# Attention operand packing: a second q/k pack buffer in retired prologue memory, whole-batch packing DMAs, and a new DRAM layout for the key parts

A Trainium2 kernel in raw Bass, reviewed for correctness before it was run.

## The reference

~~~python
import numpy as np
import jax
import jax.numpy as jnp
def _softmax(x, axis=-1):
    return jax.nn.softmax(x, axis=axis)
def _gelu(x):
    return jax.nn.gelu(x, approximate=True)
def _silu(x):
    return jax.nn.silu(x)
def _sigmoid(x):
    return jax.nn.sigmoid(x)
def _layernorm(x, axis=-1, eps=1e-05):
    m = jnp.mean(x, axis=axis, keepdims=True)
    v = jnp.var(x, axis=axis, keepdims=True)
    return (x - m) / jnp.sqrt(v + eps)
def _scatter_add(tgt, idx, src, axis=0):
    return tgt.at[idx].add(src)
def _segment_sum(src, seg, n):
    return jax.ops.segment_sum(src, seg, n)
kernel_name = 'mk_prb_d1_jaxref_r8_34d001'
def setup_inputs(seed: int=0):
    np.random.seed(seed)
    _w = jnp.asarray
    def _L0_attn_setup():
        import jax, jax.numpy as jnp
        import numpy as np
        B, T, D = (1, 256, 512)
        H, G = (32, 8)
        HD = D // H
        REP = H // G
        KV_DIM = 2 * HD * G
        key = jax.random.key(seed)
        k0, k1, k2, k3 = jax.random.split(key, 4)
        x = jax.random.normal(k0, (B, T, D), dtype=jnp.float32)
        Wq = jax.random.normal(k1, (D, D), dtype=jnp.float32) * 0.02
        Wkv = jax.random.normal(k2, (D, KV_DIM), dtype=jnp.float32) * 0.02
        Wo = jax.random.normal(k3, (D, D), dtype=jnp.float32) * 0.02
        bo = jnp.zeros((D,), dtype=jnp.float32)
        return {'x': x, 'Wq': Wq, 'Wkv': Wkv, 'Wo': Wo, 'bo': bo}
    _L0_attn_in = _L0_attn_setup()
    def _L0_ffn_setup():
        import jax, jax.numpy as jnp
        import numpy as np
        H = 512
        I = 256
        E = 16
        TOPK = 4
        SI = 256
        key = jax.random.key(seed)
        ks = jax.random.split(key, 9)
        s = 0.02
        return {'hidden_states': jax.random.normal(ks[0], (2, 256, H), dtype=jnp.float32), 'gate_w': jax.random.normal(ks[1], (E, H), dtype=jnp.float32) * s, 'bias': jnp.zeros((E,), dtype=jnp.float32), 'Wg': jax.random.normal(ks[2], (E, I, H), dtype=jnp.float32) * s, 'Wu': jax.random.normal(ks[3], (E, I, H), dtype=jnp.float32) * s, 'Wd': jax.random.normal(ks[4], (E, H, I), dtype=jnp.float32) * s, 'Sg': jax.random.normal(ks[5], (SI, H), dtype=jnp.float32) * s, 'Su': jax.random.normal(ks[6], (SI, H), dtype=jnp.float32) * s, 'Sd': jax.random.normal(ks[7], (H, SI), dtype=jnp.float32) * s}
    _L0_ffn_in = _L0_ffn_setup()
    _d = {'L0_attn_x': _L0_attn_in['x'], 'L0_attn_Wq': _L0_attn_in['Wq'], 'L0_attn_Wkv': _L0_attn_in['Wkv'], 'L0_attn_Wo': _L0_attn_in['Wo'], 'L0_attn_bo': _L0_attn_in['bo'], 'L0_ffn_gate_w': _L0_ffn_in['gate_w'], 'L0_ffn_bias': _L0_ffn_in['bias'], 'L0_ffn_Wg': _L0_ffn_in['Wg'], 'L0_ffn_Wu': _L0_ffn_in['Wu'], 'L0_ffn_Wd': _L0_ffn_in['Wd'], 'L0_ffn_Sg': _L0_ffn_in['Sg'], 'L0_ffn_Su': _L0_ffn_in['Su'], 'L0_ffn_Sd': _L0_ffn_in['Sd']}
    _x0 = _d['L0_attn_x']
    _d['L0_attn_x'] = jax.random.normal(jax.random.fold_in(jax.random.key(seed), 1), (4, 256, 512), dtype=_x0.dtype)
    del _x0
    return _d
def reference(L0_attn_x, L0_attn_Wq, L0_attn_Wkv, L0_attn_Wo, L0_attn_bo, L0_ffn_gate_w, L0_ffn_bias, L0_ffn_Wg, L0_ffn_Wu, L0_ffn_Wd, L0_ffn_Sg, L0_ffn_Su, L0_ffn_Sd):
    def _L0_attn_ref(x, Wq, Wkv, Wo, bo):
        import jax, jax.numpy as jnp
        import numpy as np
        B, T, D = (1, 256, 512)
        H, G = (32, 8)
        HD = D // H
        REP = H // G
        KV_DIM = 2 * HD * G
        b, t, d = x.shape
        q = jnp.dot(x, Wq).reshape(b, t, H, HD).transpose(0, 2, 1, 3)
        kv = jnp.dot(x, Wkv).reshape(b, t, G, 2, HD).transpose(2, 3, 0, 1, 4)
        k, v = (kv[:, 0], kv[:, 1])
        k = jnp.broadcast_to(k[:, :, None], (G, b, REP, t, HD)).reshape(b, H, t, HD)
        v = jnp.broadcast_to(v[:, :, None], (G, b, REP, t, HD)).reshape(b, H, t, HD)
        scores = jnp.einsum('bhqd,bhkd->bhqk', q, k)
        causal = jnp.triu(jnp.ones((t, t), dtype=bool), 1)
        scores = jnp.where(causal[None, None], -jnp.inf, scores)
        weights = jax.nn.softmax(scores * (1.0 / HD ** 0.5), axis=-1)
        ctx = jnp.einsum('bhqk,bhkd->bhqd', weights, v)
        ctx = ctx.transpose(0, 2, 1, 3).reshape(b, t, d)
        return jnp.dot(ctx, Wo) + bo
    def _L0_ffn_ref(hidden_states, gate_w, bias, Wg, Wu, Wd, Sg, Su, Sd):
        import jax, jax.numpy as jnp
        import numpy as np
        H = 512
        I = 256
        E = 16
        TOPK = 4
        SI = 256
        orig_shape = hidden_states.shape
        x = hidden_states.reshape(-1, orig_shape[-1])
        scores = jax.nn.sigmoid(x @ gate_w.T) + bias
        topk_w, topk_idx = jax.lax.top_k(scores, TOPK)
        topk_w = topk_w / (jnp.sum(topk_w, axis=-1, keepdims=True) + 1e-20)
        cw = jnp.sum(jax.nn.one_hot(topk_idx, E, dtype=x.dtype) * topk_w[..., None], axis=1)
        g = jnp.einsum('th,eih->eti', x, Wg)
        u = jnp.einsum('th,eih->eti', x, Wu)
        z = jax.nn.silu(g) * u
        zw = z * cw.T[:, :, None]
        out = jnp.einsum('eti,ehi->th', zw, Wd)
        out = out + jax.nn.silu(x @ Sg.T) * (x @ Su.T) @ Sd.T
        return out.reshape(orig_shape)
    x = L0_attn_x
    xn = _layernorm(x, axis=-1)
    x = x + _L0_attn_ref(xn, L0_attn_Wq, L0_attn_Wkv, L0_attn_Wo, L0_attn_bo) + _L0_ffn_ref(xn, L0_ffn_gate_w, L0_ffn_bias, L0_ffn_Wg, L0_ffn_Wu, L0_ffn_Wd, L0_ffn_Sg, L0_ffn_Su, L0_ffn_Sd)
    return x
_drawn_inputs = setup_inputs
def setup_inputs(seed=0):
    import zlib
    import numpy as np
    out = dict(_drawn_inputs(seed))
    spreads = {'L0_attn_bo': (0.0, 0.1), 'L0_ffn_bias': (0.0, 0.53)}
    factors = {'L0_attn_Wq': 8.0,
     'L0_ffn_gate_w': 4.329,
     'L0_ffn_Wg': 3.313,
     'L0_ffn_Wu': 3.262,
     'L0_ffn_Wd': 3.241}
    for name, (base, spread) in spreads.items():
        noise = np.random.default_rng([zlib.crc32(name.encode()), seed]).standard_normal(out[name].shape)
        drawn = base * np.exp(spread * noise) if base else spread * noise
        out[name] = jnp.asarray(drawn.astype(out[name].dtype))
    for name, factor in factors.items():
        out[name] = (out[name] * factor).astype(out[name].dtype)
    return out
~~~

## The kernel before

This version passed the check below.

Parts that the change does not touch are left out, as marked.

~~~python
from contextlib import ExitStack
import concourse.bass as bass
from concourse import mybir
F32 = mybir.dt.float32
F32R = mybir.dt.float32r
BF16 = mybir.dt.bfloat16
F16 = mybir.dt.float16
I32 = mybir.dt.int32
ALU = mybir.AluOpType
ACT = mybir.ActivationFunctionType
AX = mybir.AxisListType
P = 128
B, T, D = 4, 256, 512
NTOK = B * T
NT = NTOK // P
KD = D // P
H, G = 32, 8
HD = D // H
REP = H // G
QT = T // P
NE, TOPK, FI = 16, 4, 256
FK = FI // P
NSLOT = (TOPK * NTOK + (NE - TOPK) + NE * (P - 1)) // P
BESIDE = ((0, 1), (2,), (3,), (4, 5), (6,), (7, 8), (9,), (10, 11))
SPS = sum(len(s) for s in BESIDE)
assert B * SPS == NSLOT + 1 and SPS % 2 == 0
NCOL = 1 + NSLOT
WCOLS = KD * 2 * FI + FK * D
GUC = KD * 2 * FI
PARTS = (slice(0, GUC), slice(GUC, WCOLS))
HALVES = (slice(0, GUC // 2), slice(GUC // 2, GUC))
STEPS = HALVES + PARTS[1:]
VG = G * HD + NE
TERMS = ((0, 0), (1, 0), (2, 0), (0, 1), (1, 1), (0, 2))
QROWS = len(TERMS) * HD
MROWS = 2
VCOL = 3 * HD + 1
QF = H * HD // P
UNITS = 2 + 2 * B
EARLY = 4
SCALE = HD ** -0.5
BIG = 1.0e30
EPS = 1e-5
class Steps:
    def __init__(self, eng, sem):
        self.eng, self.sem, self.n = eng, sem, 0
    def did(self, instruction):
        instruction.then_inc(self.sem, 1)
        self.n += 1
    def wait(self):
        self.eng.wait_ge(self.sem, self.n)
def block_program(nc, x, wqk, wvg, wo, bo, ebias, wexp, out):
    xn_rows = nc.dram_tensor("xn_rows", [NTOK + P, D], F32, kind="Internal").ap()
    q_parts = nc.dram_tensor("q_parts", [B, HD, 3, H, T], BF16, kind="Internal").ap()
    k_parts = nc.dram_tensor("k_parts", [3, G, HD, NTOK], BF16, kind="Internal").ap()
    ctx = ExitStack()
    with ctx:
        def sb(name, shape, dt):
            return ctx.enter_context(nc.sbuf_tensor(name, shape, dt))
        def sem(name):
            return ctx.enter_context(nc.semaphore(name))
        xn = sb("xn", [P, NT, D], F32)
        xT = sb("xT", [P, KD, NTOK], F32)
        wraw = sb("wraw", [P, 2, WCOLS], F32)
        wsplit = sb("wsplit", [P, 2, 2, WCOLS], F32R)
        wqk_sb = sb("wqk_sb", [P, KD, (H + G) * HD], F32)
        wo_sb = sb("wo_sb", [P, KD, D], F32)
        bo_sb = sb("bo_sb", [P, D], F32)
# ... lines 69 to 135 left out
        def as_bf16(a, cols):
            return a.bitcast(BF16)[:, 0:cols]
        at_row = as_bf16(xflat[:, 2048:4096], 4096).rearrange("p (k t n) -> p k t n", k=TOPK, t=NT)
        at_col = as_bf16(xg[:, :, :].rearrange("p a d -> p (a d)"), 1536).rearrange("p (k t n) -> p k t n", k=TOPK, t=NT)
        col_token = as_bf16(xflat[:, 256:1792], 3072).rearrange("p (k t c n) -> p k t c n", k=TOPK, t=NT, n=NCOL)
        col_gate = (wo_sb[:, 0:3, :].rearrange("p k n -> p (k n)").bitcast(BF16)
                    .rearrange("p (k t c n) -> p k t c n", k=TOPK, t=NT, n=NCOL))
        col_gate3 = (plo[:, :, :].rearrange("p a n -> p (a n)").bitcast(BF16)[:, 1152:2688]
                     .rearrange("p (k t n) -> p k t n", k=TOPK, t=NT))
        psum = ctx.enter_context(nc.psum_tensor("psum", [P, 8, 512], F32))
        def bank(i, cols=512):
            return psum[:, i, 0:cols]
        def sems(names):
            return [sem(n) for n in names.split()]
        (const_ready, sqrt_in, sqrt_done, dve_step, pool_step, xn_ready, xnT_ps, xnT_sb, exp_table, vg_ps, vg_done,
         rexp_done, mask_ready, ranks_ps, slots_known, rows_set, cols_set, tokens_set, gates_set, table_ps, tab_ready,
         v_ready) = sems(
            "const_ready sqrt_in sqrt_done dve_step pool_step xn_ready xnT_ps xnT_sb exp_table vg_ps vg_done "
            "rexp_done mask_ready ranks_ps slots_known rows_set cols_set tokens_set gates_set table_ps tab_ready v_ready")
        (xt_ps, xt_high, xt_sb, gu_ps, th_done, z_done, zt_ps, zt_high, zt_sb, dn_ps, y_sb, shared_done,
         xs_high, xs_low, ws_high, ws_low, *w_ready_high_low) = sems(
            "xt_ps xt_high xt_sb gu_ps th_done z_done zt_ps zt_high zt_sb dn_ps y_sb shared_done "
            "xs_high xs_low ws_high ws_low gu_ready down_ready gu_high down_high gu_low down_low")
        w_ready, w_high, w_low = (w_ready_high_low[i:i + 2] for i in (0, 2, 4))
        (proj_ps, hi_done, rem_done, mid_done, lo_done, ones_set, max_ps, negm_done, negm_split, nmT_ps, nmT_sb, nm_in, st_ps, exp_done, masked,
         hi16_done, lo16_done, pv_ps, csum_done, ctx_done, ct_ps, ct_sb, wo_ps, att_sb, att_out) = sems(
            "proj_ps hi_done rem_done mid_done lo_done ones_set max_ps negm_done negm_split nmT_ps nmT_sb nm_in st_ps exp_done masked "
            "hi16_done lo16_done pv_ps csum_done ctx_done ct_ps ct_sb wo_ps att_sb att_out")
        wvg_in, wqk_in, wo_in, small_in = sems("wvg_in wqk_in wo_in small_in")
        x_in = [sem(f"x_in{i}") for i in range(4)]
        we_in = [[sem(f"{part}_in{i}") for i in range(2)] for part in ("gu", "down")]
        base_in = [sem(f"base_in{i}") for i in range(2)]
        stored = [sem(f"stored{i}") for i in range(2)]
        xg_in = [sem(f"xg_in{i}") for i in range(2)]
        y_out = [sem(f"y_out{i}") for i in range(2)]
        xn_stored = [sem(f"xn_stored{i}") for i in range(2)]
        parts_out = [sem(f"parts_out{i}") for i in range(2)]
        packed = [sem(f"packed{i}") for i in range(2)]
        def arrivals(e):
            return e // 2 + 1 + e % 2
        HALF_PACK = 6 * 16
        def unit_parts(u):
            return slice(2 * (u % 2), 2 * (u % 2) + 2)
        def units_out(u):
            return 16 if u < 2 else 16 + 32 * (u // 2)
        def unit_bank(u):
            return min(u, 3)
        U1 = NT + 1
        GU, XT, DN, PV = 5, 6, 7, 4
        ZB, NM = 3, PV
        WO = (PV, 3)
        TRB = (0, 1, GU, XT)
        block = ctx.enter_context(nc.Block())
        def pack_half(eng, half, b):
            heads = slice(H // 2 * half, H // 2 * (half + 1))
            groups = slice(G // 2 * half, G // 2 * (half + 1))
            for part, (first, terms) in enumerate(((0, 3), (3, 2), (5, 1))):
                rows = slice(HD * first, HD * (first + terms))
                eng.dma_start(q_pack[rows, heads, :].rearrange("r h t -> r (h t)"),
                              q_parts[b, :, 0:terms, heads, :].rearrange("r c h t -> r c (h t)")).then_inc(packed[half], 16)
                eng.dma_start(k_pack[rows, groups, :].rearrange("r c t -> r (c t)"),
                              k_parts[part, 2 * b + half, :, :].rearrange("r (a n) -> r a n", a=1)
                              .broadcast_to([HD, terms, NTOK])).then_inc(packed[half], 16)
        def q_rows(b, f):
            return q_parts[b, :, :, P // HD * f:P // HD * (f + 1), :].rearrange("r c h t -> h r c t")
        @block.sync
        def _(sp):
            for i in range(4):
                sp.dma_start(xn[:, 2 * i:2 * i + 2, :],
                             x[2 * i * P:(2 * i + 2) * P, :].rearrange("(t p) d -> p t d", p=P)).then_inc(x_in[i], 16)
            sp.dma_start(wvg_sb[:, :, :], wvg).then_inc(wvg_in, 16)
            sp.dma_start(ebias_sb[:, :], ebias.rearrange("(a n) -> a n", a=1).broadcast_to([P, NE])).then_inc(small_in, 16)
            sp.dma_start(bo_sb[:, :], bo.rearrange("(a n) -> a n", a=1).broadcast_to([P, D])).then_inc(small_in, 16)
            sp.dma_start(wqk_sb[:, :, :], wqk).then_inc(wqk_in, 16)
            def load_base(t):
                sp.dma_start(base[:, t % 2, :], x[t * P:(t + 1) * P, :]).then_inc(base_in[t % 2], 16)
            for part, cols in enumerate(PARTS):
                sp.dma_start(wraw[:, 1, cols], wexp[NE, :, cols]).then_inc(we_in[part][1], 16)
            for t in range(NT):
                sp.wait_ge(xn_ready, t + 1)
                sp.dma_start(xn_rows[t * P:(t + 1) * P, :], xn[:, t, :]).then_inc(xn_stored[t // 4], 16)
            load_base(0)
            load_base(1)
            def store_unit(u):
                sp.wait_ge(lo_done, u + 1)
                if u < 2:
                    sp.dma_start(k_parts[:, :, :, 2 * T * u:2 * T * (u + 1)].rearrange("c g r t -> (g r) c t"),
                                 parts[:, :, unit_parts(u), :].rearrange("p c f t -> p c (f t)")).then_inc(parts_out[u % 2], 16)
                else:
                    b, half = divmod(u - 2, 2)
                    for i in range(2):
                        sp.dma_start(q_rows(b, 2 * half + i), parts[:, :, 2 * (u % 2) + i, :]).then_inc(parts_out[u % 2], 16)
            for u in range(EARLY):
                store_unit(u)
            sp.wait_ge(parts_out[1], units_out(1))
            sp.wait_ge(parts_out[0], units_out(2))
            sp.wait_ge(ones_set, 1)
            pack_half(sp, 0, 0)
            sp.wait_ge(parts_out[1], units_out(3))
            pack_half(sp, 1, 0)
            for part, cols in enumerate(PARTS):
                sp.dma_start(wraw[:, 0, cols], wexp[0, :, cols]).then_inc(we_in[part][0], 16)
            sp.wait_ge(ws_low, len(STEPS))
            for part, cols in enumerate(PARTS):
                sp.dma_start(wraw[:, 1, cols], wexp[1, :, cols]).then_inc(we_in[part][1], 16)
            for t in range(NT):
                if EARLY + t < UNITS:
# ... lines 243 to 247 left out
                if t < 2:
                    sp.wait_ge(we_in[t][0], 16)
                    sp.sem_inc(w_ready[t], 1)
            def announce(part, e):
                sp.wait_ge(we_in[part][e % 2], 16 * arrivals(e))
                sp.sem_inc(w_ready[part], 1)
            def load(part, e):
                sp.wait_ge(w_low[part], (2 - part) * (e - 1))
                sp.dma_start(wraw[:, e % 2, PARTS[part]], wexp[e, :, PARTS[part]]).then_inc(we_in[part][e % 2], 16)
            sp.wait_ge(table_ps, 2)
            sp.dma_start(wo_sb[:, :, :], wo).then_inc(wo_in, 16)
            announce(0, 1)
            for e in range(2, NE):
                load(0, e)
                if e > 2:
                    announce(1, e - 2)
                announce(0, e)
                if e > 2:
                    load(1, e - 1)
# ... lines 267 to 270 left out
        def _(pool):
# ... lines 272 to 303 left out
            pool.sem_inc(const_ready, 1)
            pool.wait_ge(small_in, 32)
            half_rows = NTOK + P // 2
            pool.dma_start(out[NTOK:half_rows, :], bo_sb[0:P // 2, :]).then_inc(y_out[0], 16)
            pool.dma_start(out[half_rows:NTOK + P, :], bo_sb[P // 2:P, :]).then_inc(y_out[1], 16)
            pool.dma_start(xn_rows[NTOK:NTOK + P, :], bo_sb[:, :]).then_inc(att_out, 16)
            def third_part(u):
                pool.wait_ge(mid_done, u + 1)
                nc.gpsimd.tensor_tensor(parts[:, 2, unit_parts(u), :].rearrange("p f t -> p (f t)"), rest[u % 2],
                                        parts[:, 1, unit_parts(u), :].rearrange("p f t -> p (f t)"),
# ... lines 314 to 316 left out
            for k in range(TOPK):
                if k % 2 == 0:
                    third_part(EARLY + k // 2)
                pool.wait_ge(cols_set, k + 1)
                for c in range(2):
                    nc.gpsimd.tensor_tensor(col_token[:, k, :, c], at_col[:, k],
                                            token_b[:, c, :].rearrange("p (t a) -> p t a", a=1).broadcast_to([P, NT, NCOL]),
                                            ALU.mult).then_inc(tokens_set, 1)
            for k in range(TOPK):
                if k == 2:
                    third_part(EARLY + 2)
                for c in range(3):
                    nc.gpsimd.tensor_tensor(col_gate3[:, k] if c == 2 else col_gate[:, k, :, c], at_col[:, k],
                                            gate3[:, c, :, k:k + 1].broadcast_to([P, NT, NCOL]), ALU.mult).then_inc(gates_set, 1)
            for u in range(EARLY + 3, UNITS):
                third_part(u)
            pool.wait_ge(att_out, 16)
            pool.wait_ge(gates_set, 3 * TOPK)
            pool.wait_ge(tab_ready, 1)
            for each in xn_stored:
                pool.wait_ge(each, 8 * NT)
            def rows_of(s):
                return bass.IndirectOffsetOnAxis(ap=tab[:, s + 1, 0:1].bitcast(I32), axis=0)
            def gather(s, par, free):
                if free is not None:
                    pool.wait_ge(xt_ps, free)
                nc.gpsimd.indirect_dma_start(out=xg[:, par, :], out_offset=None, in_=xn_rows,
                                             in_offset=rows_of(s)).then_inc(xg_in[par], 16)
            def causal(b, g):
                pool.wait_ge(exp_done, G * b + g + 2)
                first = pexp[:, g % 2, 0:1024].rearrange("p (r q) -> p r q", r=REP)[:, :, 0:P]
                second = pexp[:, g % 2, 1024:1536].rearrange("p (r q) -> p r q", r=REP)
                for block_ in (first, second):
                    nc.gpsimd.affine_select(out=block_, in_=block_, compare_op=ALU.is_ge, fill=0.0, base=0,
                                            pattern=[[0, REP], [1, P]], channel_multiplier=-1).then_inc(masked, 1)
            def add_rows(b, j):
                s, par = SPS * b + (j - 1), 1 - j % 2
                pool.wait_ge(y_sb, s + 3)
                pool.wait_ge(y_out[1 - par], 8 * SPS * b + 16 * ((j + 1) // 2 + 1))
                if j == 0:
                    pool.wait_ge(att_out, 16 * b + 16)
                nc.gpsimd.indirect_dma_start(out=out, out_offset=rows_of(s), in_=ysb[:, par, :], in_offset=None,
                                             compute_op=ALU.add).then_inc(y_out[par], 16)
            def down_low(place, number):
                pool.wait_ge(w_high[1], number)
                nc.gpsimd.tensor_tensor(wsplit[:, place, 1, PARTS[1]], wraw[:, place, PARTS[1]],
                                        wsplit[:, place, 0, PARTS[1]].bitcast(F32), ALU.subtract).then_inc(w_low[1], 1)
# ... lines 364 to 369 left out
            def add_attention(b):
                pool.wait_ge(att_sb, QT * b + (QT + 1))
                pool.wait_ge(y_out[0], 8 * SPS * b + (8 * SPS + 16))
                pool.dma_start(out[T * b:T * (b + 1), :].rearrange("(t p) d -> p t d", p=P), att[:, :, :],
                               accum_op=ALU.add).then_inc(att_out, 16)
            def sequence(b, last):
                for g in range(G):
                    causal(b, g)
                    for j in BESIDE[g]:
                        if not (last and j + 3 >= SPS - 1):
                            gather(SPS * b + (j + 3), 1 - j % 2, SPS * b + (j + 2))
                        s = SPS * b + j
                        if 0 < s < NSLOT:
                            down_low_of(first_in(s))
                        add_rows(b, j)
                add_attention(b)
            gather(0, 0, None)
            gather(1, 1, None)
            gather(2, 0, 1)
            down_low(0, 1)
            pool.wait_ge(att_out, 16)
            for each in stored:
                pool.wait_ge(each, 8 * NT)
            for b in range(B):
                sequence(b, b == B - 1)
            pool.wait_ge(att_out, 16 * B + 16)
        @block.scalar
        def _(act):
            S = nc.scalar.activation
# ... lines 399 to 404 left out
            def xs_high_part(n):
                act.wait_ge(xnT_sb, n + 1)
                S(xgT[:, n % 2, 0, :, :], xT[:, :, n * P:(n + 1) * P], ACT.Copy).then_inc(xs_high, 1)
            def ws_high_part(i):
                act.wait_ge(we_in[i // 2][1], 16)
# ... lines 410 to 424 left out
            act.wait_ge(exp_table, 1)
            S(rt[:, 0, :, :], vg_sb[:, :, G * HD:VG], ACT.Exp, scale=-1.0).then_inc(rexp_done, 1)
            def high_part(u):
                act.wait_ge(proj_ps, u + 1)
                if u >= 2:
                    act.wait_ge(parts_out[u % 2], units_out(u - 2))
                S(parts[:, 0, unit_parts(u), :], bank(unit_bank(u)).rearrange("p (f t) -> p f t", f=2),
                  ACT.Copy).then_inc(hi_done, 1)
# ... lines 433 to 441 left out
            def tanh(n, par):
                act.wait_ge(gu_ps, n + 1 - (n >= U1) if isinstance(n, int) else n)
                if not isinstance(n, int) or n >= 2:
                    act.wait_ge(z_done, n - 1)
# ... lines 446 to 450 left out
            def x_high(s, par):
                act.wait_ge(xt_ps, s + 1)
                S(xgT[:, par, 0, :, :], bank(XT).rearrange("p (k n) -> p k n", k=KD), ACT.Copy).then_inc(xt_high, 1)
            def weights_high(place, number, cols, part):
                act.wait_ge(w_ready[part], number)
                S(wsplit[:, place, 0, cols], wraw[:, place, cols], ACT.Copy).then_inc(w_high[part], 1)
            def first_in(s):
                return act.value_load(where[0:1, 2, s + 1:s + 2], min_val=0, max_val=NE)
# ... lines 459 to 473 left out
            for n in range(NT):
# ... lines 475 to 478 left out
                tanh(n, n % 2)
                if EARLY + n < UNITS:
                    middle_part(EARLY + n)
                if n + 2 < NT:
                    xs_high_part(n + 2)
            z_high(NT - 1, 1, XT)
            def minus_maxima(idx, half):
                act.wait_ge(nmT_ps, idx + 1)
                S(negmT[:, :], psum[0:MROWS * QT * H // 2, NM if idx else 3, 0:P], ACT.Copy).then_inc(nmT_sb, 1)
                act.wait_ge(nmT_sb, idx + 1)
                act.dma_start(q_pack[QROWS:QROWS + MROWS, H // 2 * half:H // 2 * (half + 1), :]
                              .rearrange("p h (q c) -> p (h q) c", q=QT),
                              negmT[:, :]).then_inc(nm_in, 16)
            minus_maxima(0, 0)
            for i, cols in enumerate(STEPS):
                if i == 2:
                    act.wait_ge(dn_ps, NT)
                weights_high(0, 1, cols, i // 2)
            x_high(0, 0)
            act.wait_ge(slots_known, 1)
# ... lines 499 to 502 left out
            for i in range(2):
                act.wait_ge(parts_out[i], units_out(UNITS - 2 + i))
            def numerators(b, g):
                act.wait_ge(st_ps, G * b + g + 1)
# ... lines 507 to 511 left out
                act.wait_ge(pv_ps, G * b + g + 1)
                S(phi[:, g % 2, :], pexp[:, g % 2, :], ACT.Copy).then_inc(hi16_done, 1)
            def context_evac(b):
                for qt in range(QT):
                    act.wait_ge(ct_ps, QT * b + qt + 1)
                    S(ctxT[:, qt, :, :], bank(qt).rearrange("p (k n) -> p k n", k=KD), ACT.Copy).then_inc(ct_sb, 1)
            def sequence(b, last, ahead):
                for g in range(G):
                    numerators(b, g)
                    if g % 4 == 3 and not last:
                        pack_half(act, g // 4, b + 1)
                    for j in BESIDE[g]:
                        s, par = SPS * b + j, j % 2
                        here, number = ahead
                        z_high(s + (U1 - 1), 1 - par)
                        if s + 1 < NSLOT:
                            x_high(s + 1, 1 - par)
                            gate_up_high(number)
                        if j == BESIDE[g][-1] and (g == 3 or g == 7 and not last):
                            minus_maxima(2 * b + (g // 4 + 1), 1 - g // 4)
                        if s < NSLOT:
                            tanh(s + U1, par)
                        ahead = number, first_in(s + 2) if s + 2 < NSLOT else None
                        if j == BESIDE[g][0]:
                            high16(b, g)
                        if 0 < s < NSLOT:
                            down_high(here)
                        y_evac(b, j)
                context_evac(b)
                return ahead
            ahead = None, first_in(1)
            for b in range(B):
                ahead = sequence(b, b == B - 1, ahead)
        @block.vector
        def _(dve):
            own = Steps(dve, dve_step)
            V = nc.vector
            def op(ins):
# ... lines 550 to 573 left out
            def xs_low_part(n):
                dve.wait_ge(xs_high, n + 1)
                V.tensor_tensor(xgT[:, n % 2, 1, :, :], xT[:, :, n * P:(n + 1) * P],
                                xgT[:, n % 2, 0, :, :].bitcast(F32), ALU.subtract).then_inc(xs_low, 1)
            def ws_low_part(i):
                dve.wait_ge(ws_high, i + 1)
                V.tensor_tensor(wsplit[:, 0, 1, STEPS[i]], wraw[:, 1, STEPS[i]], wsplit[:, 0, 0, STEPS[i]].bitcast(F32),
                                ALU.subtract).then_inc(ws_low, 1)
            def remainder(u):
# ... lines 583 to 585 left out
                V.tensor_tensor(rest[u % 2].rearrange("p (f t) -> p f t", f=2),
                                bank(unit_bank(u)).rearrange("p (f t) -> p f t", f=2),
                                parts[:, 0, unit_parts(u), :], ALU.subtract).then_inc(rem_done, 1)
            V.memset(negm[:, :, :, :, :], 0.0).then_inc(ones_set, 1)
            xs_low_part(0)
# ... lines 591 to 665 left out
            def columns(k):
# ... lines 667 to 669 left out
                V.tensor_tensor(at_row[:, k], lane[:, :].rearrange("p (a n) -> p a n", a=1).broadcast_to([P, NT, P]),
                                row_col[:, 0, :, k:k + 1].broadcast_to([P, NT, P]), ALU.is_equal).then_inc(rows_set, 1)
            def slot_tokens():
                dve.wait_ge(table_ps, 1)
# ... lines 674 to 678 left out
            def slot_gates():
                dve.wait_ge(table_ps, 2)
                op(V.tensor_copy(tab_f[:, 1, :], psum[:, PV, 2 * NCOL:3 * NCOL]))
                op(V.tensor_tensor(tab_f[:, 2, :], tab_f[:, 1, :], psum[:, PV, 3 * NCOL:4 * NCOL], ALU.add))
                V.tensor_tensor(tab[:, :, 1], tab_f[:, 2, :], psum[:, PV, 4 * NCOL:5 * NCOL], ALU.add).then_inc(tab_ready, 1)
            def slot_experts():
                by_slot = [P, NCOL, NE]
# ... lines 686 to 704 left out
            def gated(n, par):
                dve.wait_ge(th_done, n + 1 - (n >= U1) if isinstance(n, int) else n)
                if not isinstance(n, int) or n:
                    dve.wait_ge(z_done, n)
# ... lines 709 to 725 left out
            def maxima(m, g):
                for qt in range(QT):
                    dve.wait_ge(max_ps, QT * m + qt + 1)
                    s_ = (psum[:, 1:3, :] if qt else psum[:, 0:1, :]).rearrange("p a (r n) -> p (a r) n", n=(qt + 1) * P)
                    V.tensor_reduce(negm[:, g // 4, 0, REP * (g % 4):REP * (g % 4) + REP, qt], s_, AX.X, ALU.max,
# ... lines 731 to 767 left out
            def x_low(s, par):
                dve.wait_ge(xt_high, s + 1)
                V.tensor_tensor(xgT[:, par, 1, :, :], bank(XT).rearrange("p (k n) -> p k n", k=KD),
                                xgT[:, par, 0, :, :].bitcast(F32), ALU.subtract).then_inc(xt_sb, 1)
            def gu_low(place, number, half):
                dve.wait_ge(w_high[0], 2 * number + half)
                V.tensor_tensor(wsplit[:, place, 1, HALVES[half]], wraw[:, place, HALVES[half]],
                                wsplit[:, place, 0, HALVES[half]].bitcast(F32), ALU.subtract).then_inc(w_low[0], 1)
            def first_in(s):
                return dve.value_load(where[0:1, 2, s + 1:s + 2], min_val=0, max_val=NE)
# ... lines 778 to 799 left out
            def attention_out(b):
                for qt in range(QT):
                    dve.wait_ge(wo_ps, QT * b + qt + 1)
                    if qt == 0:
                        dve.wait_ge(att_out, 16 * b + 16)
                    V.tensor_tensor(att[:, qt, :], bank(WO[qt]), bo_sb[:, :], ALU.add).then_inc(att_sb, 1)
            def sequence(b, last, number):
                for g in range(G):
# ... lines 808 to 834 left out
        def _(pe):
            MM, TR = nc.tensor.matmul, nc.tensor.transpose
# ... lines 837 to 856 left out
            def project(u):
# ... lines 858 to 862 left out
                else:
                    b, half = divmod(u - 2, 2)
                    for i in range(2):
                        f = 2 * half + i
                        for k in range(KD):
                            last = MM(psum[:, dst, i * T:(i + 1) * T], wqk_sb[:, k, f * P:(f + 1) * P],
                                      xT[:, k, T * b:T * (b + 1)], start=k == 0, stop=k == KD - 1, skip_group_check=True)
                last.then_inc(proj_ps, 1)
            pe.wait_ge(wqk_in, 16)
            for u in range(EARLY):
# ... lines 873 to 886 left out
            last.then_inc(ranks_ps, 1)
            def split_weights(place, part, c):
                if isinstance(place, int):
                    return wsplit[:, place, part, c:c + 512]
# ... lines 891 to 900 left out
            def z_transpose(n, par, to=ZB):
                pe.wait_ge(z_done, n + 1)
                for k in range(FK):
                    last = TR(psum[:, to, k * P:(k + 1) * P], zz[:, par, k * P:(k + 1) * P], ident[:, :])
                last.then_inc(zt_ps, 1)
            def down(n, par, place):
                pe.wait_ge(zt_sb, n + 1)
                split_product(bank(DN), lambda a, k: zT[:, par, a, k, :], place, GUC, FK).then_inc(dn_ps, 1)
            def scores_for_max(b, m, g):
                for qt in range(QT):
                    keys = (qt + 1) * P
                    for r in range(REP):
                        MM(psum[:, qt * (1 + r // 2), (r % (REP // (qt + 1))) * keys:(r % (REP // (qt + 1)) + 1) * keys],
                           q_pack[0:QROWS, REP * g + r, qt * P:(qt + 1) * P], k_pack[0:QROWS, g, 0:keys],
                           start=r % (REP // (qt + 1)) == 0, stop=False, skip_group_check=True)
                    for half in range(qt + 1):
                        heads = REP // (qt + 1)
                        last = MM(psum[:, qt + half, :].rearrange("p (r n) -> p r n", r=heads)[:, :, qt * P:(qt + 1) * P],
                                  ident_b[:, :], mask_b[:, :].rearrange("p (a n) -> p a n", a=1).broadcast_to([P, heads, P]),
                                  start=False, stop=True, skip_group_check=True)
                    last.then_inc(max_ps, 1)
            def maxima_transpose(steps, half, to=NM):
                pe.wait_ge(negm_split, steps // 4)
                TR(psum[0:MROWS * QT * H // 2, to, 0:P], negm[:, half].rearrange("p c h q -> p (c h q)"),
                   ident[:, :]).then_inc(nmT_ps, 1)
            pe.wait_ge(ws_low, 2)
            for n in range(NT):
                if EARLY + n < UNITS:
                    pe.wait_ge(rem_done, EARLY + n)
                    project(EARLY + n)
                if n:
                    z_transpose(n - 1, (n - 1) % 2, XT)
                pe.wait_ge(xs_low, n + 1)
                gate_up(n % 2, 0)
                if n % 2:
                    if n == 1:
                        pe.wait_ge(packed[0], HALF_PACK)
                    else:
                        pe.wait_ge(negm_done, 2 * (n // 2))
                    scores_for_max(0, n // 2, n // 2)
                if n == 3:
                    pe.wait_ge(rows_set, TOPK)
                    pe.wait_ge(tokens_set, 2 * TOPK)
                    for m in range(NT * TOPK):
                        last = MM(psum[:, PV, 0:2 * NCOL], at_row[:, m // NT, m % NT, :],
                                  col_token[:, m // NT, m % NT].rearrange("p c n -> p (c n)"), start=m == 0,
                                  stop=m == NT * TOPK - 1, skip_group_check=True)
# ... lines 948 to 958 left out
                if n:
# ... lines 960 to 962 left out
                    down(n - 1, (n - 1) % 2, 0)
            pe.wait_ge(rem_done, UNITS)
            maxima_transpose(4, 0, 3)
            z_transpose(NT - 1, 1, XT)
            pe.wait_ge(shared_done, NT - 1)
            down(NT - 1, 1, 0)
            def scores(b, g, max_steps):
                h0 = REP * g
                pe.wait_ge(exp_done, G * b + g + 1)
                pe.wait_ge(negm_done, 2 * max_steps)
                if g % 4 == 0:
                    pe.wait_ge(nm_in, 16 * (2 * b + g // 4 + 1))
                if g == 0:
                    pe.wait_ge(att_sb, QT * b + 1)
                rows = slice(0, QROWS + MROWS)
                for pr in range(2):
                    MM(psum[:, pr, :], k_pack[rows, g, 0:P], q_pack[rows, h0 + 2 * pr:h0 + 2 * pr + 2, :],
                       start=True, stop=True)
                MM(psum[:, 2, :], k_pack[rows, g, P:T], q_pack[rows, h0:h0 + REP, P:T],
                   start=True, stop=True).then_inc(st_ps, 1)
            def weighted(b, g):
                i = G * b + g
                pe.wait_ge(lo16_done, i + 3)
                pe.wait_ge(csum_done, i + 1)
                for qt in range(QT):
                    for r in range(REP):
                        c = (qt * REP + r) * VCOL
                        parts = [(p_, kt) for kt in range(qt + 1) for p_ in (phi, plo)]
                        for m, (p_, kt) in enumerate(parts):
                            col = r * T + qt * P if kt == 0 else 2 * 512 + r * P
                            last = MM(psum[:, PV, c:c + VCOL], p_[:, g % 2, col:col + P],
                                      v_pack[:, QT * (g % B) + kt, 2 * b + g // B, 0:VCOL],
                                      start=m == 0, stop=m == len(parts) - 1, skip_group_check=True)
                last.then_inc(pv_ps, 1)
            def output_projection(b, nm_count):
# ... lines 998 to 1006 left out
                for qt in range(QT):
                    pe.wait_ge(ct_sb, QT * b + qt + 1)
                    for k in range(KD):
                        last = MM(bank(WO[qt]), ctxT[:, qt, k, :], wo_sb[:, k, :], start=k == 0, stop=k == KD - 1)
# ... lines 1011 to 1022 left out
            def sequence(b, last, before):
# ... lines 1024 to 1029 left out
                for g in range(G):
                    scores(b, g, G * b + (min(g + 4, G) if last else g + 4))
                    for j in BESIDE[g]:
# ... lines 1033 to 1038 left out
                        if not (last and j + 1 >= SPS - 1):
                            rows_transpose(s + 1, 1 - j % 2, 8 * SPS * b + 16 * ((j + 1) // 2 + 1))
                        if j == BESIDE[g][-1] and (g == 3 or g == 7 and not last):
                            pe.wait_ge(csum_done, G * b + g + 1)
                            maxima_transpose(G * b + (g + 5), 1 - g // 4)
                        if real:
                            pe.wait_ge(w_low[0], 2 * number)
                            pe.wait_ge(xt_sb, s + 1)
                            gate_up(j % 2, place)
                            if j < SPS - (2 if last else 1):
                                ahead = expert_of(s + 1)
                        if first and not (last and g >= 4):
                            pe.wait_ge(exp_done, G * b + g + 2)
                            half = 1 - g // 4
                            if g % 4 == 0:
                                pe.wait_ge(packed[half], HALF_PACK * (b + 2 - half))
                            scores_for_max(b, G * b + (g + 4), (g + 4) % G)
                        pe.wait_ge(w_low[1], prev[1])
                        pe.wait_ge(y_sb, s + 1)
                        down(s + (U1 - 1), 1 - j % 2, prev[0])
                        if first:
                            if g:
                                weighted(b, g - 1)
                        elif g == G - 1:
                            if not last:
                                pe.wait_ge(nmT_sb, 2 * b + 3)
                            weighted(b, g)
# ... lines 1066 to 1072 left out
def kernel(**inputs):
# ... lines 1074 to 1098 left out
    args = [nc.dram_tensor(name, v.shape, mybir.dt.from_np(v.dtype), kind="ExternalInput").ap() for name, v in laid.items()]
    out = nc.dram_tensor("out", (NTOK + P, D), F32, kind="ExternalOutput").ap()
# ... lines 1101 to 1104 left out
~~~

## The change

The packed q and k operands of the attention scores become double-buffered across batches. Odd batches use a second pair of packs laid over `xT` and `wqk_sb`, which are dead once the projections and the shared expert's input split are done. Each later batch is then packed by six whole-batch DMAs instead of twelve half-batch ones. SP issues them for batch 1, and ACT issues them one per step early in the preceding batch for batches 2 and 3. `k_parts` is stored with the head dimension outermost, so that two key groups form one contiguous run per row.

~~~diff
--- before.py
+++ after.py
@@ -51,9 +51,9 @@
         self.eng.wait_ge(self.sem, self.n)
 def block_program(nc, x, wqk, wvg, wo, bo, ebias, wexp, out):
     xn_rows = nc.dram_tensor("xn_rows", [NTOK + P, D], F32, kind="Internal").ap()
     q_parts = nc.dram_tensor("q_parts", [B, HD, 3, H, T], BF16, kind="Internal").ap()
-    k_parts = nc.dram_tensor("k_parts", [3, G, HD, NTOK], BF16, kind="Internal").ap()
+    k_parts = nc.dram_tensor("k_parts", [HD, 3, G, NTOK], BF16, kind="Internal").ap()
     ctx = ExitStack()
     with ctx:
         def sb(name, shape, dt):
             return ctx.enter_context(nc.sbuf_tensor(name, shape, dt))
@@ -141,8 +141,11 @@
         col_gate = (wo_sb[:, 0:3, :].rearrange("p k n -> p (k n)").bitcast(BF16)
                     .rearrange("p (k t c n) -> p k t c n", k=TOPK, t=NT, n=NCOL))
         col_gate3 = (plo[:, :, :].rearrange("p a n -> p (a n)").bitcast(BF16)[:, 1152:2688]
                      .rearrange("p (k t n) -> p k t n", k=TOPK, t=NT))
+        q_packs = (q_pack[:, :, :], xT[:, :, :].rearrange("p k n -> p (k n)").bitcast(BF16).rearrange("p (h t) -> p h t", h=H))
+        k_packs = (k_pack[:, :, :], wqk_sb[:, :, :].rearrange("p k n -> p (k n)")[:, 0:G * T // 2].bitcast(BF16)
+                   .rearrange("p (g t) -> p g t", g=G))
         psum = ctx.enter_context(nc.psum_tensor("psum", [P, 8, 512], F32))
         def bank(i, cols=512):
             return psum[:, i, 0:cols]
         def sems(names):
@@ -170,15 +173,16 @@
         y_out = [sem(f"y_out{i}") for i in range(2)]
         xn_stored = [sem(f"xn_stored{i}") for i in range(2)]
         parts_out = [sem(f"parts_out{i}") for i in range(2)]
         packed = [sem(f"packed{i}") for i in range(2)]
+        packed_next, ones_next = sem("packed_next"), sem("ones_next")
         def arrivals(e):
             return e // 2 + 1 + e % 2
-        HALF_PACK = 6 * 16
+        PACK = 6 * 16
         def unit_parts(u):
             return slice(2 * (u % 2), 2 * (u % 2) + 2)
         def units_out(u):
-            return 16 if u < 2 else 16 + 32 * (u // 2)
+            return 32 + 32 * (u // 2)
         def unit_bank(u):
             return min(u, 3)
         U1 = NT + 1
         GU, XT, DN, PV = 5, 6, 7, 4
@@ -193,10 +197,20 @@
                 rows = slice(HD * first, HD * (first + terms))
                 eng.dma_start(q_pack[rows, heads, :].rearrange("r h t -> r (h t)"),
                               q_parts[b, :, 0:terms, heads, :].rearrange("r c h t -> r c (h t)")).then_inc(packed[half], 16)
                 eng.dma_start(k_pack[rows, groups, :].rearrange("r c t -> r (c t)"),
-                              k_parts[part, 2 * b + half, :, :].rearrange("r (a n) -> r a n", a=1)
+                              k_parts[:, part, 2 * b + half, :].rearrange("r (a n) -> r a n", a=1)
                               .broadcast_to([HD, terms, NTOK])).then_inc(packed[half], 16)
+        def pack_one(eng, i, b):
+            part, first, terms = ((0, 0, 3), (1, 3, 2), (2, 5, 1))[i // 2]
+            rows = slice(HD * first, HD * (first + terms))
+            if i % 2 == 0:
+                eng.dma_start(q_packs[b % 2][rows].rearrange("r h t -> r (h t)"),
+                              q_parts[b, :, 0:terms, :, :].rearrange("r c h t -> r c (h t)")).then_inc(packed_next, 16)
+            else:
+                eng.dma_start(k_packs[b % 2][rows].rearrange("r c t -> r (c t)"),
+                              k_parts[:, part, 2 * b:2 * b + 2, :].rearrange("r (c a) n -> r c (a n)", c=1)
+                              .broadcast_to([HD, terms, 2 * NTOK])).then_inc(packed_next, 16)
         def q_rows(b, f):
             return q_parts[b, :, :, P // HD * f:P // HD * (f + 1), :].rearrange("r c h t -> h r c t")
         @block.sync
         def _(sp):
@@ -218,10 +232,11 @@
             load_base(1)
             def store_unit(u):
                 sp.wait_ge(lo_done, u + 1)
                 if u < 2:
-                    sp.dma_start(k_parts[:, :, :, 2 * T * u:2 * T * (u + 1)].rearrange("c g r t -> (g r) c t"),
-                                 parts[:, :, unit_parts(u), :].rearrange("p c f t -> p c (f t)")).then_inc(parts_out[u % 2], 16)
+                    for i in range(2):
+                        sp.dma_start(k_parts[:, :, :, T * (2 * u + i):T * (2 * u + i + 1)].rearrange("r c g t -> g r c t"),
+                                     parts[:, :, 2 * u + i, :]).then_inc(parts_out[u % 2], 16)
                 else:
                     b, half = divmod(u - 2, 2)
                     for i in range(2):
                         sp.dma_start(q_rows(b, 2 * half + i), parts[:, :, 2 * (u % 2) + i, :]).then_inc(parts_out[u % 2], 16)
@@ -253,8 +268,14 @@
                 sp.sem_inc(w_ready[part], 1)
             def load(part, e):
                 sp.wait_ge(w_low[part], (2 - part) * (e - 1))
                 sp.dma_start(wraw[:, e % 2, PARTS[part]], wexp[e, :, PARTS[part]]).then_inc(we_in[part][e % 2], 16)
+            for i in range(2):
+                sp.wait_ge(parts_out[i], units_out(UNITS - 2 + i))
+            sp.wait_ge(proj_ps, UNITS)
+            sp.wait_ge(xs_low, NT)
+            for i in range(6):
+                pack_one(sp, i, 1)
             sp.wait_ge(table_ps, 2)
             sp.dma_start(wo_sb[:, :, :], wo).then_inc(wo_in, 16)
             announce(0, 1)
             for e in range(2, NE):
@@ -382,8 +403,10 @@
                         if 0 < s < NSLOT:
                             down_low_of(first_in(s))
                         add_rows(b, j)
                 add_attention(b)
+            pool.wait_ge(proj_ps, UNITS)
+            nc.gpsimd.memset(k_packs[1][QROWS:P], 1.0).then_inc(ones_next, 1)
             gather(0, 0, None)
             gather(1, 1, None)
             gather(2, 0, 1)
             down_low(0, 1)
@@ -485,9 +508,9 @@
             def minus_maxima(idx, half):
                 act.wait_ge(nmT_ps, idx + 1)
                 S(negmT[:, :], psum[0:MROWS * QT * H // 2, NM if idx else 3, 0:P], ACT.Copy).then_inc(nmT_sb, 1)
                 act.wait_ge(nmT_sb, idx + 1)
-                act.dma_start(q_pack[QROWS:QROWS + MROWS, H // 2 * half:H // 2 * (half + 1), :]
+                act.dma_start(q_packs[idx // 2 % 2][QROWS:QROWS + MROWS, H // 2 * half:H // 2 * (half + 1), :]
                               .rearrange("p h (q c) -> p (h q) c", q=QT),
                               negmT[:, :]).then_inc(nm_in, 16)
             minus_maxima(0, 0)
             for i, cols in enumerate(STEPS):
@@ -517,10 +540,8 @@
                     S(ctxT[:, qt, :, :], bank(qt).rearrange("p (k n) -> p k n", k=KD), ACT.Copy).then_inc(ct_sb, 1)
             def sequence(b, last, ahead):
                 for g in range(G):
                     numerators(b, g)
-                    if g % 4 == 3 and not last:
-                        pack_half(act, g // 4, b + 1)
                     for j in BESIDE[g]:
                         s, par = SPS * b + j, j % 2
                         here, number = ahead
                         z_high(s + (U1 - 1), 1 - par)
@@ -536,8 +557,10 @@
                             high16(b, g)
                         if 0 < s < NSLOT:
                             down_high(here)
                         y_evac(b, j)
+                        if 0 < b < B - 1 and j < 6:
+                            pack_one(act, j, b + 1)
                 context_evac(b)
                 return ahead
             ahead = None, first_in(1)
             for b in range(B):
@@ -910,9 +933,9 @@
                 for qt in range(QT):
                     keys = (qt + 1) * P
                     for r in range(REP):
                         MM(psum[:, qt * (1 + r // 2), (r % (REP // (qt + 1))) * keys:(r % (REP // (qt + 1)) + 1) * keys],
-                           q_pack[0:QROWS, REP * g + r, qt * P:(qt + 1) * P], k_pack[0:QROWS, g, 0:keys],
+                           q_packs[m // G % 2][0:QROWS, REP * g + r, qt * P:(qt + 1) * P], k_packs[m // G % 2][0:QROWS, g, 0:keys],
                            start=r % (REP // (qt + 1)) == 0, stop=False, skip_group_check=True)
                     for half in range(qt + 1):
                         heads = REP // (qt + 1)
                         last = MM(psum[:, qt + half, :].rearrange("p (r n) -> p r n", r=heads)[:, :, qt * P:(qt + 1) * P],
@@ -933,9 +956,9 @@
                 pe.wait_ge(xs_low, n + 1)
                 gate_up(n % 2, 0)
                 if n % 2:
                     if n == 1:
-                        pe.wait_ge(packed[0], HALF_PACK)
+                        pe.wait_ge(packed[0], PACK)
                     else:
                         pe.wait_ge(negm_done, 2 * (n // 2))
                     scores_for_max(0, n // 2, n // 2)
                 if n == 3:
@@ -975,11 +998,11 @@
                 if g == 0:
                     pe.wait_ge(att_sb, QT * b + 1)
                 rows = slice(0, QROWS + MROWS)
                 for pr in range(2):
-                    MM(psum[:, pr, :], k_pack[rows, g, 0:P], q_pack[rows, h0 + 2 * pr:h0 + 2 * pr + 2, :],
+                    MM(psum[:, pr, :], k_packs[b % 2][rows, g, 0:P], q_packs[b % 2][rows, h0 + 2 * pr:h0 + 2 * pr + 2, :],
                        start=True, stop=True)
-                MM(psum[:, 2, :], k_pack[rows, g, P:T], q_pack[rows, h0:h0 + REP, P:T],
+                MM(psum[:, 2, :], k_packs[b % 2][rows, g, P:T], q_packs[b % 2][rows, h0:h0 + REP, P:T],
                    start=True, stop=True).then_inc(st_ps, 1)
             def weighted(b, g):
                 i = G * b + g
                 pe.wait_ge(lo16_done, i + 3)
@@ -1048,11 +1071,14 @@
                             if j < SPS - (2 if last else 1):
                                 ahead = expert_of(s + 1)
                         if first and not (last and g >= 4):
                             pe.wait_ge(exp_done, G * b + g + 2)
-                            half = 1 - g // 4
-                            if g % 4 == 0:
-                                pe.wait_ge(packed[half], HALF_PACK * (b + 2 - half))
+                            if b == 0 and g == 0:
+                                pe.wait_ge(packed[1], PACK)
+                            if g == 4:
+                                pe.wait_ge(packed_next, PACK * (b + 1))
+                            if b == 0 and g == 4:
+                                pe.wait_ge(ones_next, 1)
                             scores_for_max(b, G * b + (g + 4), (g + 4) % G)
                         pe.wait_ge(w_low[1], prev[1])
                         pe.wait_ge(y_sb, s + 1)
                         down(s + (U1 - 1), 1 - j % 2, prev[0])
~~~

## The check

The check is the build for the chip, then a run in the instruction-level simulator with its race detector on. The run must end, and the outputs must be finite and agree with the reference within bounds. The ways it can end:

A. it passes
B. a data race: two accesses to the same memory (SBUF, PSUM or DRAM) that nothing orders, a PSUM bank conflict among them
C. a semaphore race: a wait that different increments can meet, or an increment or clear that is not ordered with a wait and can change what the wait sees
D. deadlock or hang: instructions wait on each other for ever, whether the build finds the cycle, the simulator stops, or the run times out
E. NaN or inf turns up in an output or on the way
F. wrong values: finite, but they differ from the reference by more than the check allows
G. a read of memory that was never written or still holds another tile's data, or an access out of bounds
H. the build refuses the kernel: no space, an operand or instruction that the hardware rules do not allow, or a check of the builder such as low-precision accumulation
I. the chip stops the program with an error

## The review, before the run

**Second buffer over live memory (highest risk).**
- `q_packs[1]` covers all of `xT`: 4096 fp32 is 8192 bf16, which equals H·T. `k_packs[1]` takes 1024 fp32 of `wqk_sb`, which is 2048 bf16 and equals G·T.
- The visible readers of `xT` are the projections on PE, `xs_high_part` on ACT and `xs_low_part` on DVE. SP waits `proj_ps >= UNITS` and `xs_low >= NT` before `pack_one(sp, i, 1)`. Each `xs_low` step waits for its `xs_high`, so ACT's reads are covered too.
- `wqk_sb` is read only by `project`. Pool's memset of rows 96..127 waits `proj_ps >= UNITS`, and the DMAs write rows 0..95, so the two are disjoint.
- `xflat` cannot be `xT`, because `at_row` is filled while `xT` is still read.
- Least trust: the omitted allocations could hold another late view of `xT` or `wqk_sb`. Nothing shown has one. The visible temporaries sit in `xflat`, `xg`, `wo_sb` and `plo`.

**Reuse of each pack.**
- ACT repacks `q_packs[0]` for batch 2 during b=1, after `numerators(1, 0)` has waited `st_ps >= 9`. PE completes in order, so every score and maximum product of batch 0 is finished.
- For batch 3 the wait is `st_ps >= 17`, which retires batch 1's reads of pack 1. Batch 1's maxima use m=8..15, issued in b=0 g≥4 and b=1 g<4, so they are earlier still.
- `minus_maxima` writes rows 96–97, which `pack_one` never touches. `idx // 2 % 2` gives packs 0,0,1,1,0,0,1,1 for idx 0..7, matching the batches. The `nm_in` count in `scores` still fits: batch 1 g=0 needs 48, which is three DMAs.

**Semaphore counts.**
- `parts_out`: every unit now issues two DMAs, 32 in all. `units_out(u) = 32 + 32 * (u // 2)` gives 32, 32, 64, 64, up to 160 for units 8 and 9; five units per parity give exactly 160. Unit u+2 cannot store early, because `high_part` waits for unit u's full count first.
- `packed[half]`: six DMAs once, 96, which equals `PACK`.
- `packed_next`: 96 per batch. PE waits 96, 192 and 288 at g=4 of b=0, 1 and 2; the last batch skips that branch. Each new group of six is issued only after PE has passed the previous wait, so increments of two groups cannot mix.
- `ones_next`: one increment, awaited at b=0 g=4, before `scores(1, 0)` reads rows 96–97.

**Deadlock.**
- ACT issues its six DMAs at j=0..5, all by g=3. PE waits at g=4, after the `down` steps that `y_evac` should need up to j=5.
- SP's new waits follow its loop over the shared tiles and depend on nothing SP does later.
- Pool's wait on `proj_ps` comes after all its `third_part` calls, so PE can reach unit 9.

**Layout.**
- The k store maps partition g·16+r through `"r c g t -> g r c t"` at token `T * (2 * u + i)`, which is the old content. It has the same four-dimensional form as `q_rows`, which already passes.
- In `pack_one`, `k_parts[:, part, 2 * b:2 * b + 2, :]` gives a run of 2·NTOK = 2048 = G·T. Groups 2b and 2b+1 land in slots 0–3 and 4–7, as the two halves did. Row order r·terms+term agrees between q and k.
- `pack_half` drops the same indices in the new order and still yields [16, terms, 1024].
- The DMAs copy bf16 to bf16, so there is no cast on the hardware queues. The Trainium skill's page on DMA limits casts to the GpSimd path.

**Initialisation and numerics.**
- Rows 96–97 of both k packs hold ones, and batch 3 keeps the ones written for batch 1. Rows past 97 are not read.
- The products and their order are unchanged. SBUF use is unchanged, and only two semaphores are added.

Chances: A 83%, B 7%, C 1%, D 3%, E 1%, F 2%, G 1%, H 2%, I 0%.
Forecast: A.

## The result

The version failed with a data race.

~~~text
RaceCondition: Serialization hazard (Pool instruction with Q7 core 6 writing SBUF partitions 96-111 then Pool instruction with Q7 core 0 writing SBUF partitions 96-111): the earlier instruction is Pool instruction #56 and engine Pool is only synchronized with Pool instructions through #54 when the current instruction issues; two Q7 cores both reading, or both writing, the same 16 SBUF partitions at the same time can corrupt data and hang the Pool engine (seen on trn2 hardware). Make the Pool engine wait for the earlier instruction's completion before it issues the current one.
Earlier instruction:
I-365 :  PL TensorTensor wait:S[mid_done]>=10 out=[dt.bfloat16@stage_set+2560:[[4096, 128], [1, 512]]] in=[dt.float32@plo_set:[[1536, 128], [1, 512]], dt.bfloat16@stage_set+1536:[[4096, 128], [1, 512]]] op=AluOpType.subtract  update:S[lo_done]++1
Current instruction:
I-372 :  PL Memset wait:S[proj_ps]>=10 out=[dt.bfloat16@wqk_sb_set+491520:[[5120, 32], [1, 2048]]] mode=Const constant=16256  update:S[ones_next]++1
~~~

## The repair

A later version passed the same check. Against the failing version:

~~~diff
--- before.py
+++ after.py
@@ -399,22 +399,24 @@
                     for j in BESIDE[g]:
                         if not (last and j + 3 >= SPS - 1):
                             gather(SPS * b + (j + 3), 1 - j % 2, SPS * b + (j + 2))
                         s = SPS * b + j
                         if 0 < s < NSLOT:
                             down_low_of(first_in(s))
                         add_rows(b, j)
                 add_attention(b)
             pool.wait_ge(proj_ps, UNITS)
+            pool.wait_ge(lo_done, UNITS)
             nc.gpsimd.memset(k_packs[1][QROWS:P], 1.0).then_inc(ones_next, 1)
             gather(0, 0, None)
             gather(1, 1, None)
             gather(2, 0, 1)
+            pool.wait_ge(ones_next, 1)
             down_low(0, 1)
             pool.wait_ge(att_out, 16)
             for each in stored:
                 pool.wait_ge(each, 8 * NT)
             for b in range(B):
                 sequence(b, b == B - 1)
             pool.wait_ge(att_out, 16 * B + 16)
         @block.scalar
         def _(act):
~~~

## Which parts matter

Each of these was run through the same check:

- only the part of the repair at lines 408 to 408 (from `nc.gpsimd.memset(k_packs[1][QROWS:P], 1.0).then_inc(ones_next, 1)`) of the failing version: failed with a data race, as before
- only the part of the repair at lines 412 to 412 (from `down_low(0, 1)`) of the failing version: failed with a data race, as before

## Why

**The fault.** The change adds `nc.gpsimd.memset(k_packs[1][QROWS:P], 1.0)` to the Pool stream. `QROWS` is 6 × 16 = 96, so the memset covers 32 partitions starting at 96. The tool shows the same: `wqk_sb_set+491520` with a row of 5120 bf16 elements, and 96 × 5120 = 491520. According to the message, Q7 core 0 writes partitions 96-111 in this instruction, so the checker deals cores out from the instruction's own start partition.

The earlier instruction waits `mid_done>=10`. In `third_part`, which waits `u + 1`, that is unit 9, the last trip of `for u in range(EARLY + 3, UNITS)`. It covers 128 partitions from 0, so core 6 writes partitions 96-111. Two different cores therefore write the same 16 partitions. The bytes do not overlap: one output is in `stage_set`, the other in `wqk_sb_set`. The hazard is over partition groups and cores.

**Why nothing orders them.** Program order on Pool does not hold one core back until another has finished. The Trainium skill's "GPSIMD Engine Reference" says that a core goes on to the next instruction once its own share is done. What orders the two is a wait that can be met only after the earlier instruction's completion, directly or through another engine.

Between unit 9's `third_part` and the memset, Pool waits on `att_out`, `gates_set`, `tab_ready`, `xn_stored` and `proj_ps`.
- `gates_set` counts instructions issued before units 7, 8 and 9.
- `proj_ps >= UNITS` guards the reads of `wqk_sb` by `project`. Unit 9's projection feeds its high part, remainder and middle part, and only then its third part. The wait is already met before that instruction can start, so it says nothing about its end.
- The instruction's own increment goes to `lo_done`, on which Pool does not wait here.

The checker accordingly credits Pool only through #54, while the earlier instruction is #56. The exact chain that reaches #54 runs partly through lines left out.

**The second place.** The next Pool compute instruction after the memset is `down_low(0, 1)`, with three gathers between. It is a `tensor_tensor` over all partitions, so by the same counting cores 6 and 7 write 96-127, the partitions that cores 0 and 1 write in the memset. Its wait on `w_high[1]` counts ACT's copies and orders nothing against the memset.

**The repair.** `pool.wait_ge(lo_done, UNITS)` makes Pool wait until all ten units are complete, the reported instruction included. `pool.wait_ge(ones_next, 1)` makes it wait for the memset before `down_low(0, 1)`. Each line alone still failed with a data race, so both are needed and neither is idle. Both wait on the completion increment of the earlier instruction. That is real ordering, and the form the message asks for, so it cures the fault. The addressing, DMAs and counts of the new buffers were left as they were, and the repaired version passed.

**Not settled.** The messages of the two partial runs are not printed. It follows from the code, but is not shown, that the first line alone leaves the memset against `down_low`, and that the second alone leaves the reported pair.

## On a chip

The tool message says that this overlap of Q7 cores can corrupt data and hang the Pool engine, and that it was seen on trn2 hardware, so it is more than a checker's objection. The Trainium skill's "GPSIMD Engine Reference" supports the missing ordering between cores, though its measured harm is a stale read. Whether this kernel's timing would bring the two instructions together on a chip is shown by nothing.

## The review in hindsight

The review forecast A and gave B 7%. The step that fell short is "Pool's memset of rows 96..127 waits `proj_ps >= UNITS`, and the DMAs write rows 0..95, so the two are disjoint." What it says is true, but it judged the memset only by the bytes it writes and by PE's reads of `wqk_sb`. It did not ask what orders the memset against Pool's own instructions.

The deadlock section came within a step: "Pool's wait on `proj_ps` comes after all its `third_part` calls". That is exactly the order that leaves unit 9's `third_part` possibly in flight, but it was used only to show progress.

Two things could be read before any run. The slice `[QROWS:P]` starts at partition 96, while the `tensor_tensor` instructions printed before and after it span all 128 partitions. No wait between them names `lo_done`, nor `ones_next` before `down_low(0, 1)`. The GPSIMD page says that consecutive Pool instructions are no barrier between cores. It spells out the read case, not two writers, and its statement that core k owns partitions 16k to 16k+15, read as absolute partitions, would give core 6 in both instructions, so a firm forecast was harder than a suspicion.

The place named as least trustworthy, a late view of `xT` or `wqk_sb` in the omitted allocations, played no part in the failure. The repaired version passed with the overlays unchanged.

## What to carry to other kernels

When a Pool instruction with an operand that starts at a partition other than 0 is added among full-width ones, work out which Q7 core serves each group of 16 partitions, counting from each operand's start partition as the message does for the two outputs here, in it and in every Pool instruction before or after it that can be in flight beside it. Check the instruction after the new one as well as the one before: here each wait alone still failed. A wait that is already met before the earlier instruction can start proves nothing about its end.
